# A change to a kernel

A Trainium2 kernel in raw Bass. Each change is traced through the code before it is run; then its result is given, and at the end why.

## The inputs

From the reference program:

~~~python
kernel_name = 'mk_conv_seq_d2_conv_nchw192_914bc8'
~~~

The reference program's inputs, by name, type and shape:

~~~text
x: float32 [8, 192, 64, 64]
L0_conv_ln_w: float32 [192]
L0_conv_ln_b: float32 [192]
L0_conv_in_proj_w: float32 [384, 192]
L0_conv_conv_w: float32 [192, 1, 3, 3]
L0_conv_conv_b: float32 [192]
L0_conv_x_proj_w: float32 [4, 20, 192]
L0_conv_dt_proj_w: float32 [4, 192, 12]
L0_conv_dt_proj_b: float32 [4, 192]
L0_conv_A_log: float32 [4, 192, 4]
L0_conv_Ds: float32 [4, 192]
L0_conv_out_norm_w: float32 [192]
L0_conv_out_norm_b: float32 [192]
L0_conv_out_proj_w: float32 [192, 192]
L1_conv_g_w: float32 [96, 192]
L1_conv_g_b: float32 [96]
L1_conv_theta_w: float32 [96, 192]
L1_conv_theta_b: float32 [96]
L1_conv_phi_w: float32 [96, 192]
L1_conv_phi_b: float32 [96]
L1_conv_W_w: float32 [192, 96]
L1_conv_W_b: float32 [192]
~~~

## The kernel

This version passes the check below. Parts that the changes do not touch are left out, as marked.

~~~python
from contextlib import ExitStack
import numpy as np
import concourse.bass as bass
from concourse import mybir
F32 = mybir.dt.float32
F32R = mybir.dt.float32r
ALU = mybir.AluOpType
ACT = mybir.ActivationFunctionType
AX = mybir.AxisListType
B, C, HH, WW = 8, 192, 64, 64
L = HH * WW
P = 128
R = C - P
NS, RANK, K = 4, 12, 4
O = 96
T = 512
NCH = L // T
RPC = T // WW
NX = RANK + 2 * NS
NT = NS + NS // 2
NP = NT // 2
LO = 32
PW = WW + 2
G = K * NCH
MT = L // P
MP = MT // 2
NU = 4 * NCH
ALOG_MAX = 85.0
V_LNW, V_LNB, V_CB, V_DS, V_ONW, V_ONB, V_WB = 0, 2, 4, 6, 14, 16, 18
V_A, V_TAP, V_TB, V_PB, NV = 20, 44, 62, 63, 64
def build(nc, nb, x, vec, w_in, w_x, w_dt, sel, fold, ident, w_out, w_att, gb, w_w, out):
    xr = x.rearrange("b c h w -> b c (h w)")
    outr = out.rearrange("b c h w -> b c (h w)")
    ctx = ExitStack()
    with ctx:
        def sb(name, shape, dt=F32, where=ctx):
            return where.enter_context(nc.sbuf_tensor(name, shape, dt))
        def sem(name):
            return ctx.enter_context(nc.semaphore(name))
        pad0 = sb("pad0", [P, PW * PW])
        pad1 = sb("pad1", [P, PW * PW])
        gate = sb("gate", [P, 2, L])
# ... lines 43 to 48 left out
        ctx.push(kx)
        vecs = sb("vecs", [P, NV])
        negA = sb("negA", [P, K * NT])
        dsum = sb("dsum", [P, 2])
        eps = sb("eps", [P, 1])
        win0 = sb("win0", [P, 4 * P])
        win1 = sb("win1", [R, 4 * P])
        wx0 = sb("wx0", [P, K * 64])
        wx1 = sb("wx1", [P, K * 64])
        wdt = sb("wdt", [NX + 1, K * 2 * P])
        selr = sb("selr", [64, NT * P], F32R)
        foldw = sb("foldw", [P, R])
        eye = sb("eye", [P, P])
        skip0 = sb("skip0", [P, P])
        skip1 = sb("skip1", [P, R])
        avg = sb("avg", [P, P])
        wo0 = sb("wo0", [P, C])
        wo1 = sb("wo1", [R, C])
        wa0 = sb("wa0", [P, 3 * O])
        wa1 = sb("wa1", [R, 3 * O])
        gbr = sb("gbr", [1, O])
        ww = sb("ww", [O, C])
        ones = sb("ones", [P, P])
        padi = [pad0[:, :].rearrange("p (h w) -> p h w", w=PW), pad1[:, :].rearrange("p (h w) -> p h w", w=PW)]
        Y = [pad0, pad1]
        def chunk(t, c, order, lo=0, hi=P):
            if order == 0:
                return t[lo:hi, bass.ds(c * T, T)].rearrange("p (a b) -> p a b", b=WW)
            return t[lo:hi, 0:L].rearrange("p (h w) -> p w h", w=WW)[:, bass.ds(c * RPC, RPC), :]
        def flat(ap):
            return ap.rearrange("p (a b) -> p a b", b=WW)
        vx = ExitStack()
        gth = sb("gth", [P, MT, O + 1], F32R, where=vx)
        gtl = sb("gtl", [P, MT, O + 1], F32R, where=vx)
        thf = sb("thf", [O, T], where=vx)
        thc = [[sb(f"thc{q}{i}", [O + 1, T], F32R, where=vx) for i in range(2)] for q in range(2)]
        mx = sb("mx", [P, 4, NU // 4], where=vx)
        lnx = ExitStack()
        xa = sb("xa", [P, 2, T], where=lnx)
        xb = sb("xb", [R, 2, T], where=lnx)
        da = sb("da", [P, T], where=lnx)
        db = sb("db", [R, T], where=lnx)
        sqa = sb("sqa", [P, T], where=lnx)
        sqb = sb("sqb", [R, T], where=lnx)
        lnv = sb("lnv", [P, T], where=lnx)
        rstd = sb("rstd", [P, T], where=lnx)
        na = sb("na", [P, T], where=lnx)
        nb_ = sb("nb", [R, T], where=lnx)
        oa = sb("oa", [P, T], where=lnx)
        ob = sb("ob", [R, T], where=lnx)
        yt = sb("yt", [R, 2, T], where=lnx)
        phf = sb("phf", [O, T], where=lnx)
        zs = sb("zs", [P, 2, T], where=lnx)
        cs = sb("cs", [P, 2, T], where=lnx)
        lnx.close()
        aty = ExitStack()
        pf = sb("pf", [P, 2, 2, T], where=aty)
# ... lines 106 to 127 left out
        ps = ctx.enter_context(nc.psum_tensor("ps", [P, 8, T], F32))
        rows = [nc.dram_tensor(f"rows{i}", [NS, T], F32, kind="Internal").ap() for i in range(2)]
        s_load = sem("s_load")
        stage_done = sem("stage_done")
        mark = sem("mark")
        stages = 4
        def barrier(eng, b, n):
            eng.sem_inc(mark, 1)
            eng.drain().then_inc(stage_done, 1)
            eng.wait_ge(stage_done, b * (5 * stages) + (5 * (n + 1) + 5))
            eng.sem_inc(mark, 1)
        S = {n: sem(n) for n in (
            "consts_set", "dsum_set", "borders_set", "scan_set", "att_set", "thc_set", "mx_link",
            "x_loaded0", "x_loaded1", "x_free", "mean_ready", "dev_ready", "sq_ready", "var_ready", "rstd_ready",
            "scaled", "norm_ready", "z_ready", "xc_ready", "zs_ready", "gate_ready", "tap_ready",
            "conv_link", "conv_ready", "cs_ready", "u_ready",
            "xdbl_ready", "xd_ready", "xhi_ready", "xlo_ready", "dtpre_ready", "soft_ready", "res_ready", "sp_ready",
            "dt_ready", "du_ready", "dA_ready", "rows_saved", "b_loaded0", "b_loaded1", "cbc_ready", "dbu_ready", "scan_link",
            "hc_ready", "summed", "y0_added", "y1_added", "zero_h",
            "yt_ready", "mix_link", "gated_ready", "mixed", "x1_ready", "phi_ready", "phf_ready", "phh_ready", "phl_ready",
            "gt_ready", "gth_ready", "gtl_ready",
            "theta_ready", "thf_ready", "thh_ready", "thl_ready", "top_ready", "top_read", "nmx_ready", "shift_ready",
            "thc_ready", "st_ready", "pf_ready", "ph_ready", "pl_ready", "pv_ready", "yraw_ready", "den_ready", "inv_link", "rden_ready",
            "rb_ready", "yn_ready", "wy_ready", "fin_ready", "out_stored")}
        block = ctx.enter_context(nc.Block())
        LOADS = [(vecs[:, :], vec), (win0[:, :], w_in[0:P]), (win1[:, :], w_in[P:C]), (wx0[:, :], w_x[0:P]), (wx1[:, :], w_x[P:2 * P]),
                 (wdt[:, :], w_dt), (foldw[:, :], fold), (eye[:, :], ident), (wo0[:, :], w_out[0:P]), (wo1[:, :], w_out[P:C]),
                 (wa0[:, :], w_att[0:P]), (wa1[:, :], w_att[P:C]), (gbr[:, :], gb), (ww[:, :], w_w), (gate[0:64, 0, 0:12 * P], sel)]
        NL = 16 * len(LOADS)
        def run_chunks(eng, b, body):
            def place(k, n):
                k, n = k + n // NCH, n % NCH
                return (k, n if k < 2 else NCH - 1 - n) if 0 <= k < K else None
            for k in range(K):
                for n in range(NCH):
                    body(k, n % 2, b * G + (k * NCH + n), place(k, n - 1), place(k, n), place(k, n + 1), place(k, n + 2))
        def run_project(eng, step):
            step(-1, 1, "n")
            step(0, 0, "np")
            step(1, 1, "np")
            step(2, 0, "npc")
            with eng.Fori(0, (NCH - 4) // 2) as cc:
                for e in range(2):
                    step(cc * 2 + (3 + e), (3 + e) % 2, "npcu")
            step(NCH - 1, 1, "pcu")
            step(NCH, 0, "cu")
            step(NCH + 1, 1, "cu")
            step(NCH + 2, 0, "u")
        def run_mix(eng, step):
            step(-1, 1, "n")
            step(0, 0, "np")
            with eng.Fori(0, (NCH - 4) // 2) as cc:
                for e in range(2):
                    step(cc * 2 + (1 + e), (1 + e) % 2, "np")
            step(NCH - 3, 1, "np")
            step(NCH - 2, 0, "np")
            step(NCH - 1, 1, "p")
# ... lines 185 to 190 left out
        TOPS = [0] + [2] * 7 + [3] * 6 + [0] * 2
        FIRST_TOP = [sum(TOPS[:m]) for m in range(MP)]
        assert sum(TOPS) == NU
        LAG = 2
        DEN_AT, RB_AT, WY_AT, WR_AT = 3, 4, 7, 9
        @block.sync
        def _(sp):
            for dst, src in LOADS:
                sp.dma_start(dst, src).then_inc(s_load, 16)
            sp.wait_ge(s_load, NL)
            barrier(sp, 0, -1)
            with sp.Fori(0, nb) as b:
                def loads(n):
                    with sp.Fori(0, NCH // 2) as cc:
                        for q in range(2):
                            i = (b * 2 + n) * NCH + cc * 2 + q
                            sp.wait_ge(S["x_free"], i + 1)
                            sl = bass.ds((cc * 2 + q) * T, T)
                            sp.dma_start(xa[:, q, :], xr[b, 0:P, sl]).then_inc(S[f"x_loaded{q}"], 16)
                            sp.dma_start(xb[:, q, :], xr[b, P:C, sl]).then_inc(S[f"x_loaded{q}"], 16)
                loads(0)
                barrier(sp, b, 0)
                def body(k, par, g, before, now, nxt, after):
                    sp.wait_ge(S["xd_ready"], g + 1)
                    sp.wait_ge(S["dbu_ready"], g * NP + 1)
                    sp.dma_start(rows[par], xd[RANK:RANK + NS, :]).then_inc(S["rows_saved"], 16)
                    sp.wait_ge(S["rows_saved"], g * 16 + 32)
                    whole = rows[par].rearrange("n t -> (n t)").unsqueeze(0).to_broadcast([P, NS * T])
                    sp.dma_start(bs[par][:, 0:2, :, :].rearrange("p q e t -> p (q e t)"), whole).then_inc(S[f"b_loaded{par}"], 16)
                    for half in range(2):
                        part = rows[par].rearrange("(e w) t -> w e t", w=2)[half:half + 1].to_broadcast([R, 2, T])
                        sp.dma_start(bs[par][half * R:half * R + R, 2, :, :], part).then_inc(S[f"b_loaded{par}"], 16)
                run_chunks(sp, b, body)
                barrier(sp, b, 1)
                loads(1)
                barrier(sp, b, 2)
                with sp.Fori(0, NCH) as c:
                    sp.wait_ge(S["fin_ready"], (b * NCH + c) * 2 + 4)
                    sl = bass.ds(c * T, T)
                    sp.dma_start(outr[b, 0:P, sl], fa[:, 0, :]).then_inc(S["out_stored"], 16)
                    sp.dma_start(outr[b, P:C, sl], fa[0:R, 1, :]).then_inc(S["out_stored"], 16)
                sp.wait_ge(S["out_stored"], b * (32 * NCH) + (32 * NCH + 32))
                barrier(sp, b, 3)
        @block.tensor
        def _(pe):
            mm = pe.matmul
            barrier(pe, 0, -1)
            def mean_of(bank, a, r, s):
                mm(ps[:, bank, :], avg[:, :], a, start=True, stop=False)
                mm(ps[:, bank, :], avg[0:R, :], r, start=False, stop=True).then_inc(S[s], 1)
            with pe.Fori(0, nb) as b:
                def two(bank, part):
                    w0 = slice(part * P, part * P + P)
                    mm(ps[:, bank, :], win0[:, w0], na[:, :], start=True, stop=False)
                    return mm(ps[:, bank, :], win1[:, w0], nb_[:, :], start=False, stop=True)
                def step(c, par, which):
                    i, j = b * NCH + c, b * NCH + (c + 1)
                    n = (b * 2) * NCH + (c + 1)
                    q = 1 - par
                    if "n" in which:
                        pe.wait_ge(S[f"x_loaded{q}"], (b * 2) * (16 * NCH) + (c + 1 - q) * 16 + 32)
                        mean_of(0, xa[:, q, :], xb[:, q, :], "mean_ready")
                    if "p" in which:
                        pe.wait_ge(S["norm_ready"], i * 2 + 4)
                        pe.wait_ge(S["gate_ready"], i + 1)
                        two(4, 2)
                        two(5, 3).then_inc(S["z_ready"], 1)
                    if "n" in which:
                        pe.wait_ge(S["sq_ready"], n * 2 + 2)
                        mean_of(1, sqa[:, :], sqb[:, :], "var_ready")
                    if "p" in which:
                        pe.wait_ge(S["tap_ready"], i * 2 + 2)
                        two(2, 0)
                        two(3, 1).then_inc(S["xc_ready"], 1)
                run_project(pe, step)
                barrier(pe, b, 0)
                def xdbl(k, c, g):
                    pe.wait_ge(S["xlo_ready"], g + 1)
                    order = k % 2
                    mm(flat(ps[0:64, 0, :]), wx0[:, k * 64:k * 64 + 64], chunk(u[:, 0], c, order), start=True, stop=False,
                       skip_group_check=True)
                    mm(flat(ps[0:64, 0, :]), wx1[:, k * 64:k * 64 + 64], chunk(u[:, 1], c, order), start=False,
                       stop=True, skip_group_check=True).then_inc(S["xdbl_ready"], 1)
# ... lines 274 to 312 left out
                def body(k, par, g, before, now, nxt, after):
                    if after:
                        xdbl(*after, g + 2)
                    if before:
                        sum_rest(*before, g - 1)
                    spread(1, par, g)
                    if after:
                        dtproj(after[0], g + 2)
                    sum_first(*now, g)
                    spread(2, par, g)
                    sum_second(g)
                    if nxt:
                        spread(0, 1 - par, g + 1)
# ... lines 326 to 331 left out
                run_chunks(pe, b, body)
                sum_rest(K - 1, 0, g_0 + G - 1)
                barrier(pe, b, 1)
                i_0 = b * NCH
                def theta_of(xa_, xb_):
                    mm(ps[0:O, 7, :], wa0[:, 0:O], xa_, start=True, stop=False)
                    mm(ps[0:O, 7, :], wa1[:, 0:O], xb_, start=False, stop=True).then_inc(S["theta_ready"], 1)
                def top(j, i, par, t, m, bank):
                    if j == 0:
                        pe.wait_ge(S["thh_ready"], i + 1)
                    pe.wait_ge(S["top_read"], i * NU + (j + 1))
                    mm(ps[:, bank, :], thc[par][0][0:O, t * P:(t + 1) * P], phh[0:O, bass.ds(m * T, T)],
                       start=True, stop=True).then_inc(S["top_ready"], 1)
                def early_top(c, t):
                    m = c - 1
                    if t == 0:
                        pe.wait_ge(S["phh_ready"], i_0 + c)
                        pe.wait_ge(S["thh_ready"], i_0 + 1)
                    pe.wait_ge(S["top_read"], i_0 * NU + m * 4 + (t + 1))
                    mm(ps[:, 6 + t % 2, :], thc[0][0][0:O, t * P:(t + 1) * P], phh[0:O, bass.ds(m * T, T)],
                       start=True, stop=True).then_inc(S["top_ready"], 1)
                def step(c, par, which):
                    i, j = b * NCH + c, b * NCH + (c + 1)
                    n = (b * 2 + 1) * NCH + (c + 1)
                    q = 1 - par
                    if "n" in which:
                        pe.wait_ge(S["yt_ready"], j + 1)
                        mean_of(0, pad0[:, bass.ds((c + 1) * T, T)], yt[:, q, :], "mean_ready")
                    if "p" in which:
                        pe.wait_ge(S["gated_ready"], i * 2 + 4)
                        for bank, lo, hi in ((2, 0, P), (3, P, C)):
                            mm(ps[0:hi - lo, bank, :], wo0[:, lo:hi], oa[:, :], start=True, stop=False)
                            m = mm(ps[0:hi - lo, bank, :], wo1[:, lo:hi], ob[:, :], start=False, stop=True)
                        m.then_inc(S["mixed"], 1)
                    if "n" in which:
                        pe.wait_ge(S["sq_ready"], n * 2 + 2)
                        mean_of(1, sqa[:, :], sqb[:, :], "var_ready")
                    early = "p" in which and not (isinstance(c, int) and c == 0)
                    if early:
                        early_top(c, 0)
                        early_top(c, 1)
                    if "p" in which:
                        pe.wait_ge(S["x1_ready"], i * 2 + 2)
                        pe.wait_ge(S["phl_ready"], i + 1)
                        mm(ps[0:O, 4, :], wa0[:, O:2 * O], na[:, :], start=True, stop=False)
                        mm(ps[0:O, 4, :], wa1[:, O:2 * O], nb_[:, :], start=False, stop=True)\
                            .then_inc(S["phi_ready"], 1)
                        if not early:
                            theta_of(na[:, :], nb_[:, :])
                        pe.wait_ge(S["gtl_ready"], i + 1)
                        for t in range(T // P):
                            dst = ps[:, 5, t * P:t * P + O]
                            mm(dst, na[:, t * P:(t + 1) * P], wa0[:, 2 * O:3 * O], start=True, stop=False)
                            mm(dst, nb_[:, t * P:(t + 1) * P], wa1[:, 2 * O:3 * O], start=False, stop=False)
                            m = mm(dst, ones[0:1, :], gbr[:, :], start=False, stop=True)
                        m.then_inc(S["gt_ready"], 1)
                    if early:
                        early_top(c, 2)
                        early_top(c, 3)
                run_mix(pe, step)
                barrier(pe, b, 2)
                def theta(c, i, before):
                    if before:
                        pe.wait_ge(S["fin_ready"], i * 2 - 2)
                    theta_of(pad0[:, bass.ds(c * T, T)], pad1[0:R, bass.ds(c * T, T)])
                def shift(i):
# ... lines 398 to 488 left out
        def _(act):
            A = act.activation
            act.preload_act_table_set("natural_log_exp_and_others")
            act.wait_ge(s_load, NL)
            A(selr[:, :], gate[0:64, 0, NT * P:2 * NT * P], ACT.Copy)
            act.wait_ge(S["consts_set"], 1)
            A(negA[:, :], negA[:, :], ACT.Exp).then_inc(S["consts_set"], 1)
            barrier(act, 0, -1)
            with act.Fori(0, nb) as b:
                def squares(n):
                    act.wait_ge(S["dev_ready"], n * 2 + 2)
                    A(sqa[:, :], da[:, :], ACT.Square).then_inc(S["sq_ready"], 1)
                    A(sqb[:, :], db[:, :], ACT.Square).then_inc(S["sq_ready"], 1)
                def deviation(n):
                    act.wait_ge(S["var_ready"], n + 1)
                    A(lnv[:, :], ps[:, 1, :], ACT.Ln, bias=eps[:, :]).then_inc(S["rstd_ready"], 1)
                    act.wait_ge(S["rstd_ready"], n * 2 + 1)
                    A(rstd[:, :], lnv[:, :], ACT.Exp, scale=-0.5).then_inc(S["rstd_ready"], 1)
                def sigmoid(dst, src, name, at):
                    A(dst, src, ACT.Exp, scale=-1.0).then_inc(S[name], 1)
                    act.wait_ge(S[name], at + 1)
                    A(dst, dst, ACT.Ln, bias=1.0).then_inc(S[name], 1)
                    act.wait_ge(S[name], at + 2)
                    A(dst, dst, ACT.Exp, scale=-1.0).then_inc(S[name], 1)
                def step(c, par, which):
                    i, j = b * NCH + c, b * NCH + (c + 1)
                    n = (b * 2) * NCH + (c + 1)
                    if "n" in which:
                        squares(n)
                    if "u" in which:
                        w = b * NCH + (c - 3)
                        act.wait_ge(S["conv_ready"], w * 2 + 2)
                        act.wait_ge(S["u_ready"], w + 1)
                        sigmoid(cs[:, :, :], u[:, :, bass.ds((c - 3) * T, T)], "cs_ready", w * 3)
                    if "p" in which:
                        act.wait_ge(S["z_ready"], i + 1)
                        act.wait_ge(S["gate_ready"], i + 1)
                        sigmoid(zs[:, :, :], ps[:, 4:6, :], "zs_ready", i * 3)
                    if "n" in which:
                        deviation(n)
                    if "p" in which:
                        act.wait_ge(S["xc_ready"], i + 1)
                        for r in range(2):
                            A(padi[r][:, bass.ds(c * RPC + 1, RPC), 1:1 + WW], flat(ps[:, 2 + r, :]), ACT.Copy)
                        for r in range(2):
                            A(u[:, r, bass.ds(c * T, T)], ps[:, 2 + r, :], ACT.Identity,
                              bias=vecs[:, V_CB + r:V_CB + r + 1],
                              scale=vecs[:, V_TAP + 9 * r + 4:V_TAP + 9 * r + 5]).then_inc(S["tap_ready"], 1)
                run_project(act, step)
                barrier(act, b, 0)
# ... lines 539 to 571 left out
                def body(k, par, g, before, now, nxt, after):
                    s = g * NP
                    decay(k, 1, 0, s + 1, par, g)
                    if after:
                        copy_xd(g + 2)
                    decay(k, 1, 1, s + 1, par, g)
                    if before:
                        add_y1(*before, g - 1)
                    decay(k, 2, 0, s + 2, par, g)
                    if after:
                        soft_abs(g + 2)
                    decay(k, 2, 1, s + 2, par, g)
                    if after:
                        soft_exp(g + 2)
                    if nxt:
                        decay(nxt[0], 0, 0, s + 3, 1 - par, g + 1)
                        decay(nxt[0], 0, 1, s + 3, 1 - par, g + 1)
                    if after:
                        copy_high(par, g + 2)
                        soft_log(par, g + 2)
                    add_y0(*now, g)
# ... lines 593 to 608 left out
                def split_theta(i, par):
                    act.wait_ge(S["theta_ready"], i + 1)
                    A(thf[:, :], ps[0:O, 7, :], ACT.Identity, bias=vecs[0:O, V_TB:V_TB + 1])\
                        .then_inc(S["thf_ready"], 1)
                    act.wait_ge(S["thf_ready"], i + 1)
                    A(thc[par][0][0:O, :], thf[:, :], ACT.Copy).then_inc(S["thh_ready"], 1)
                def copy_rem(c, q):
                    A(yt[:, q, :], pad1[R:P, bass.ds(c * T, T)], ACT.Copy).then_inc(S["yt_ready"], 1)
                def step(c, par, which):
                    i, j = b * NCH + c, b * NCH + (c + 1)
                    n = (b * 2 + 1) * NCH + (c + 1)
                    if "n" in which:
                        squares(n)
                        deviation(n)
                    if "p" in which:
                        act.wait_ge(S["x1_ready"], i * 2 + 2)
                        A(pad0[:, bass.ds(c * T, T)], na[:, :], ACT.Copy)
                        A(pad1[0:R, bass.ds(c * T, T)], nb_[:, :], ACT.Copy)
                        act.wait_ge(S["phi_ready"], i + 1)
                        A(phf[:, :], ps[0:O, 4, :], ACT.Identity, bias=vecs[0:O, V_PB:V_PB + 1])\
                            .then_inc(S["phf_ready"], 1)
                        act.wait_ge(S["phf_ready"], i + 1)
                        A(phh[0:O, bass.ds(c * T, T)], phf[:, :], ACT.Copy).then_inc(S["phh_ready"], 1)
                        if not isinstance(c, int) or c + 2 < NCH:
                            copy_rem(c + 2, par)
                        act.wait_ge(S["gt_ready"], i + 1)
                        A(gth[:, bass.ds(c * 4, 4), 0:O], ps[:, 5, :].rearrange("p (t n) -> p t n", n=P)[:, :, 0:O],
                          ACT.Copy).then_inc(S["gth_ready"], 1)
                        act.wait_ge(S["phl_ready"], i + 2)
                        if isinstance(c, int) and c == 0:
                            split_theta(i, 0)
# ... lines 640 to 643 left out
                def take_shift(i, par):
                    act.wait_ge(S["thl_ready"], i + 1)
                    act.wait_ge(S["shift_ready"], i + 1)
                    A(thc[par][0][O:O + 1, :], ps[O:O + 1, 7, :], ACT.Copy).then_inc(S["thc_ready"], 1)
                def read_sum(i):
                    act.wait_ge(S["pv_ready"], i * MP + (MP + 2))
                    act.wait_ge(S["yn_ready"], i + 1)
                    A(yraw[:, :], ps[0:O + 1, 4, :], ACT.Copy).then_inc(S["yraw_ready"], 1)
                i_0 = b * NCH
                def attend(c, par, before, nxt):
                    i = i_0 + c
                    for mp in range(MP):
# ... lines 656 to 667 left out
                        act.wait_ge(S["pv_ready"], s + 1)
                        A(ph[:, mp % 2, :, :], pf[:, mp % 2, :, :], ACT.Copy).then_inc(S["ph_ready"], 1)
                act.wait_ge(S["thc_set"], b * 2 + 2)
                take_shift(i_0, 0)
                run_attend(act, attend)
                read_sum(i_0 + (NCH - 1))
                barrier(act, b, 3)
        @block.gpsimd
        def _(pool):
            pool.wait_ge(s_load, NL)
            pool.memset(avg[:, :], 1.0 / C)
            pool.memset(ones[:, :], 1.0)
            pool.memset(eps[:, :], 1e-5)
            barrier(pool, 0, -1)
            with pool.Fori(0, nb) as b:
                for t in padi:
                    for edge in (t[:, 0:1, :], t[:, PW - 1:PW, :], t[:, 1:PW - 1, 0:1], t[:, 1:PW - 1, PW - 1:PW]):
                        m = pool.memset(edge, 0.0)
                        m.then_inc(S["borders_set"], 1)
                def step(c, par, which):
                    j = b * NCH + (c + 1)
                    if "u" in which:
                        w = b * NCH + (c - 3)
                        pool.wait_ge(S["cs_ready"], w * 3 + 3)
                        sl = bass.ds((c - 3) * T, T)
                        pool.tensor_tensor(u[:, :, sl], u[:, :, sl], cs[:, :, :], ALU.mult).then_inc(S["u_ready"], 1)
                    if "n" in which:
                        pool.wait_ge(S["scaled"], j * 2 + 2)
                        if "p" in which:
                            pool.wait_ge(S["xc_ready"], j)
                        pool.sem_inc(mark, 1)
                        pool.tensor_scalar(na[:, :], da[:, :], vecs[:, V_LNW:V_LNW + 1], vecs[:, V_LNB:V_LNB + 1],
                                           ALU.mult, ALU.add).then_inc(S["norm_ready"], 1)
                        pool.tensor_scalar(nb_[:, :], db[:, :], vecs[0:R, V_LNW + 1:V_LNW + 2],
                                           vecs[0:R, V_LNB + 1:V_LNB + 2], ALU.mult, ALU.add)\
                            .then_inc(S["norm_ready"], 1)
                run_project(pool, step)
                barrier(pool, b, 0)
                def residue(par, g):
                    pool.wait_ge(S["res_ready"], g + 1)
# ... lines 708 to 716 left out
                def drive(q, s, par, g):
                    if q == 0:
                        pool.wait_ge(S[f"b_loaded{par}"], (g - par) * 24 + 48)
                    pool.wait_ge(S["scan_link"], s * 2 + 2)
                    r = 0 if 2 * q < NS else 1
                    pool.tensor_tensor(dbu[:, q, :, :], bs[par][:, q, :, :],
                                       du[:, r:r + 1, :].to_broadcast([P, 2, T]), ALU.mult).then_inc(S["dbu_ready"], 1)
                def body(k, par, g, before, now, nxt, after):
                    if nxt:
                        residue(1 - par, g + 1)
                        times_u(*nxt, 1 - par, g + 1)
                        for q in range(NP):
                            drive(q, (g + 1) * NP + q, 1 - par, g + 1)
                g_0 = b * G
                residue(0, g_0)
                times_u(0, 0, 0, g_0)
                for q in range(NP):
                    drive(q, g_0 * NP + q, 0, g_0)
                run_chunks(pool, b, body)
                barrier(pool, b, 1)
                for n, (t, v) in enumerate(((phh[O:O + 1, :], 1.0), (phl[O:O + 1, :], 0.0), (gth[:, :, O:O + 1], 1.0),
                                            (gtl[:, :, O:O + 1], 0.0))):
                    pool.memset(t.bitcast(F32), v).then_inc(S["att_set"], 1)
                    pool.wait_ge(S["att_set"], b * 4 + (n + 1))
                    pool.sem_inc(mark, 1)
                barrier(pool, b, 2)
                barrier(pool, b, 3)
        @block.vector
        def _(dve):
            TT, TS, STT = dve.tensor_tensor, dve.tensor_scalar, dve.scalar_tensor_tensor
            dve.wait_ge(s_load, NL)
            TS(negA[:, :], vecs[:, V_A:V_A + K * NT], ALOG_MAX, None, ALU.min).then_inc(S["consts_set"], 1)
            for r in range(2):
                dve.tensor_reduce(dsum[:, r:r + 1], vecs[:, V_DS + 4 * r:V_DS + 4 * r + 4], AX.X, ALU.add)\
                    .then_inc(S["dsum_set"], 1)
            dve.wait_ge(S["dsum_set"], 2)
            TS(skip0[:, :], eye[:, :], dsum[:, 0:1], None, ALU.mult)
            TS(skip1[R:P, :], eye[R:P, R:P], dsum[R:P, 1:2], None, ALU.mult)
            dve.wait_ge(S["consts_set"], 2)
            TS(negA[:, :], negA[:, :], -1.0, None, ALU.mult)
            for name, n in (("x_free", 2), ("fin_ready", 2), ("gated_ready", 2), ("norm_ready", 2), ("gate_ready", 1), ("tap_ready", 2), ("u_ready", 1),
# ... lines 758 to 766 left out
            with dve.Fori(0, nb) as b:
                def deviate(n, srca, srcb):
                    dve.wait_ge(S["mean_ready"], n + 1)
                    TT(da[:, :], srca, ps[:, 0, :], ALU.subtract).then_inc(S["dev_ready"], 1)
                    TT(db[:, :], srcb, ps[0:R, 0, :], ALU.subtract).then_inc(S["dev_ready"], 1)
                FIRST_TAPS = 7
                def convolve(c, part):
# ... lines 774 to 784 left out
                def step(c, par, which):
                    i, j = b * NCH + c, b * NCH + (c + 1)
                    n = (b * 2) * NCH + (c + 1)
                    q = 1 - par
                    if "n" in which:
                        dve.wait_ge(S["norm_ready"], j * 2 + 2)
                        deviate(n, xa[:, q, :], xb[:, q, :])
                        dve.wait_ge(S["dev_ready"], n * 2 + 2)
                        dve.sem_inc(S["x_free"], 1)
                    if "c" in which:
                        dve.wait_ge(S["borders_set"], b * 8 + 8)
                        if isinstance(c, int) and c > NCH:
                            dve.wait_ge(S["tap_ready"], (b * NCH + (c - 2)) * 2 + 4)
                        else:
                            dve.wait_ge(S["tap_ready"], (b * NCH + (c - 1)) * 2 + 4)
                        convolve(c - 2, 0)
                    if "n" in which:
                        dve.wait_ge(S["rstd_ready"], n * 2 + 2)
                        TT(da[:, :], da[:, :], rstd[:, :], ALU.mult).then_inc(S["scaled"], 1)
                        TT(db[:, :], db[:, :], rstd[0:R, :], ALU.mult).then_inc(S["scaled"], 1)
                    if "p" in which:
                        dve.wait_ge(S["zs_ready"], i * 3 + 3)
                        TT(gate[:, :, bass.ds(c * T, T)], ps[:, 4:6, :], zs[:, :, :], ALU.mult)\
                            .then_inc(S["gate_ready"], 1)
                    if "c" in which:
                        convolve(c - 2, 1)
# ... lines 811 to 815 left out
                dve.sem_inc(S["scan_set"], 1)
# ... lines 817 to 820 left out
                def residue(g):
                    dve.wait_ge(S["soft_ready"], g * 4 + 3)
                    STT(ze[:, :, :], ze[:, :, :], -1.0, za[:, :, :], ALU.add, ALU.subtract).then_inc(S["res_ready"], 1)
                def softplus(par, g):
                    dve.wait_ge(S["sp_ready"], g + 1)
# ... lines 826 to 841 left out
                def body(k, par, g, before, now, nxt, after):
                    for q in range(NP):
                        s = g * NP + q
                        scans(k, q, s)
                        times_c(q, s)
                        if q == 0 and nxt:
                            softplus(1 - par, g + 1)
                    if after:
                        low_half(par, g + 2)
                        residue(g + 2)
                    if nxt and nxt[0] != k:
                        end = T - 1 if nxt[0] < 2 else 0
                        dve.wait_ge(S["hc_ready"], g * NP + (NP + 3))
                        dve.sem_inc(mark, 1)
                        dve.memset(h[:, :, end:end + 1], 0.0).then_inc(S["zero_h"], 1)
                        dve.wait_ge(S["zero_h"], b * (K + 1) + (k + 3))
                        dve.sem_inc(mark, 1)
# ... lines 859 to 866 left out
                i_0 = b * NCH
                dve.memset(mx[:, :, 0:1], -3.0e38).then_inc(S["mx_link"], 1)
                def low_theta(i, par):
                    dve.wait_ge(S["thh_ready"], i + 1)
                    TT(thc[par][1][0:O, :], thf[:, :], thc[par][0][0:O, :].bitcast(F32), ALU.subtract)\
                        .then_inc(S["thl_ready"], 1)
                def early_top(m, t, col, bank):
                    dve.wait_ge(S["top_ready"], i_0 * NU + m * 4 + (t + 1))
                    dve.tensor_reduce(mx[:, t, col:col + 1], ps[:, bank, :], AX.X, ALU.max).then_inc(S["top_read"], 1)
                def step(c, par, which):
                    i, j = b * NCH + c, b * NCH + (c + 1)
                    n = (b * 2 + 1) * NCH + (c + 1)
                    if "n" in which:
                        dve.wait_ge(S["gated_ready"], j * 2 + 2)
                        deviate(n, pad0[:, bass.ds((c + 1) * T, T)], yt[:, 1 - par, :])
                    if "p" in which:
                        dve.wait_ge(S["mixed"], i + 1)
                        dve.wait_ge(S[f"x_loaded{par}"], (b * 2 + 1) * (16 * NCH) + (c - par) * 16 + 32)
                        dve.wait_ge(S["gtl_ready"], i + 1)
                        TT(na[:, :], ps[:, 2, :], xa[:, par, :], ALU.add).then_inc(S["x1_ready"], 1)
                        TT(nb_[:, :], ps[0:R, 3, :], xb[:, par, :], ALU.add).then_inc(S["x1_ready"], 1)
                        dve.wait_ge(S["x1_ready"], i * 2 + 2)
                        dve.sem_inc(S["x_free"], 1)
                        early = not (isinstance(c, int) and c == 0)
                        if early:
                            early_top(c - 1, 0, 1 + par, 6)
                            early_top(c - 1, 1, 1 + par, 7)
                    if "n" in which:
                        dve.wait_ge(S["rstd_ready"], n * 2 + 2)
                        at = j * 4
                        link(TT(da[:, :], da[:, :], rstd[:, :], ALU.mult), "mix_link", at + 1)
                        link(TT(db[:, :], db[:, :], rstd[0:R, :], ALU.mult), "mix_link", at + 2)
                        link(TS(da[:, :], da[:, :], vecs[:, V_ONW:V_ONW + 1], vecs[:, V_ONB:V_ONB + 1],
                                ALU.mult, ALU.add), "mix_link", at + 3)
                        link(TS(db[:, :], db[:, :], vecs[0:R, V_ONW + 1:V_ONW + 2], vecs[0:R, V_ONB + 1:V_ONB + 2],
                                ALU.mult, ALU.add), "mix_link", at + 4)
                        sl = bass.ds((c + 1) * T, T)
                        TT(oa[:, :], da[:, :], gate[:, 0, sl], ALU.mult).then_inc(S["gated_ready"], 1)
                        TT(ob[:, :], db[:, :], gate[0:R, 1, sl], ALU.mult).then_inc(S["gated_ready"], 1)
                    if "p" in which:
                        sl = bass.ds(c * T, T)
                        dve.wait_ge(S["phh_ready"], i + 1)
                        TT(phl[0:O, sl], phf[:, :], phh[0:O, sl].bitcast(F32), ALU.subtract)\
                            .then_inc(S["phl_ready"], 1)
                        dve.wait_ge(S["gth_ready"], i + 1)
                        gs = bass.ds(c * 4, 4)
                        TT(gtl[:, gs, 0:O], ps[:, 5, :].rearrange("p (t n) -> p t n", n=P)[:, :, 0:O],
                           gth[:, gs, 0:O].bitcast(F32), ALU.subtract).then_inc(S["gtl_ready"], 1)
                        if early:
                            early_top(c - 1, 2, 1 + par, 6)
                            early_top(c - 1, 3, 1 + par, 7)
                            dve.wait_ge(S["top_read"], i_0 * NU + c * 4 + 2)
                            dve.wait_ge(S["mx_link"], i_0 + c)
                            TT(mx[:, :, 0:1], mx[:, :, 0:1], mx[:, :, 1 + par:2 + par], ALU.max)\
                                .then_inc(S["mx_link"], 1)
                        else:
                            low_theta(i, 0)
                run_mix(dve, step)
                barrier(dve, b, 2)
                def top(j, i):
                    dve.wait_ge(S["top_ready"], i * NU + (j + 1))
                    t, m = j // (NU // 4), j % (NU // 4)
                    dve.tensor_reduce(mx[:, t, m:m + 1], ps[:, 5 + j % 2, :], AX.X, ALU.max)\
                        .then_inc(S["top_read"], 1)
                def negate(i, first=False):
                    dve.wait_ge(S["top_read"], i * NU + NU + 2)
                    if first:
                        dve.wait_ge(S["mx_link"], i + NCH)
                        dve.tensor_reduce(nmx[:, :], mx[:, :, 0:4], AX.X, ALU.max, negate=True)\
                            .then_inc(S["nmx_ready"], 1)
# ... lines 937 to 994 left out
def kernel(x, L0_conv_ln_w, L0_conv_ln_b, L0_conv_in_proj_w, L0_conv_conv_w, L0_conv_conv_b, L0_conv_x_proj_w,
# ... lines 996 to 1000 left out
    vec = np.zeros((P, NV), np.float32)
# ... lines 1002 to 1008 left out
    ds, al, cw = f(L0_conv_Ds), f(L0_conv_A_log), f(L0_conv_conv_w).reshape(C, 9)
# ... lines 1010 to 1019 left out
    w_in = np.concatenate([wi[:, :P], rem2(wi[:, :C]), wi[:, C:C + P], rem2(wi[:, C:])], 1)
    xp, dp, db = f(L0_conv_x_proj_w), f(L0_conv_dt_proj_w), f(L0_conv_dt_proj_b)
    w_x = np.zeros((2 * P, K * 64), np.float32)
    w_dt = np.zeros((NX + 1, K * 2 * P), np.float32)
    for k in range(K):
        w_x[:C, 64 * k:64 * k + NX] = w_x[:C, 64 * k + LO:64 * k + LO + NX] = xp[k].T
        both = np.concatenate([dp[k].T, np.zeros((2 * NS, C), np.float32), db[k][None]], 0)
        w_dt[:, 2 * k * P:(2 * k + 1) * P], w_dt[:, (2 * k + 1) * P:(2 * k + 2) * P] = both[:, :P], rem2(both)
    sel = np.zeros((64, 2 * NT, P), np.float32)
# ... lines 1029 to 1044 left out
    aps = [nc.dram_tensor(n, a.shape, F32, kind="ExternalInput").ap() for n, a in arrays.items()]
    res = nc.dram_tensor("out", [_nb, C, HH, WW], F32, kind="ExternalOutput").ap()
# ... lines 1047 to 1051 left out
~~~

## The check

Each version is built for the chip and then run in the instruction-level simulator with its race detector on. The run must end, and the outputs must be finite and agree with the reference within bounds. A version can fail by a data race, a semaphore race, a deadlock, NaN or inf, wrong values, a read of memory that it has not written, or a refusal by the build. The simulator fills memory that was never written with NaN and refuses most reads of bytes that still belong to an earlier tile. The race detector takes semaphore waits and drains, with what follows from them, as order. Queue order serves between TensorE's matmuls and transposes, except in the row-tile case below; on another engine it does not order a compute instruction's write after an earlier compute instruction's read, whatever the distance. It also counts as data races, when nothing orders them, two engines on one PSUM bank and 32-partition quadrant, reads included; two matmuls from different row tiles of one tiling mode into one bank and quadrant; and two Pool instructions in which different Q7 cores both read or both write the same 16 partitions, the cores being counted from each operand's start partition. A wait on an engine's compute instruction covers its earlier compute instructions. Most reads of SBUF or PSUM bytes last written under another tensor's name are refused, padding included.

## Change 1, to the kernel above

~~~diff
--- before.py
+++ after.py
@@ -52,7 +52,7 @@
         dsum = sb("dsum", [P, 2])
         eps = sb("eps", [P, 1])
         win0 = sb("win0", [P, 4 * P])
-        win1 = sb("win1", [R, 4 * P])
+        win1 = sb("win1", [P, 4 * P])
         wx0 = sb("wx0", [P, K * 64])
         wx1 = sb("wx1", [P, K * 64])
         wdt = sb("wdt", [NX + 1, K * 2 * P])
@@ -62,11 +62,10 @@
         skip0 = sb("skip0", [P, P])
         skip1 = sb("skip1", [P, R])
         avg = sb("avg", [P, P])
-        wo0 = sb("wo0", [P, C])
-        wo1 = sb("wo1", [R, C])
+        wo0 = sb("wo0", [P, 2 * P])
+        wo1 = sb("wo1", [P, 2 * P])
         wa0 = sb("wa0", [P, 3 * O])
-        wa1 = sb("wa1", [R, 3 * O])
-        gbr = sb("gbr", [1, O])
+        wa1 = sb("wa1", [P, 3 * O])
         ww = sb("ww", [O, C])
         ones = sb("ones", [P, P])
         padi = [pad0[:, :].rearrange("p (h w) -> p h w", w=PW), pad1[:, :].rearrange("p (h w) -> p h w", w=PW)]
@@ -85,18 +84,18 @@
         mx = sb("mx", [P, 4, NU // 4], where=vx)
         lnx = ExitStack()
         xa = sb("xa", [P, 2, T], where=lnx)
-        xb = sb("xb", [R, 2, T], where=lnx)
+        xb = sb("xb", [P, 2, T], where=lnx)
         da = sb("da", [P, T], where=lnx)
         db = sb("db", [R, T], where=lnx)
         sqa = sb("sqa", [P, T], where=lnx)
-        sqb = sb("sqb", [R, T], where=lnx)
+        sqb = sb("sqb", [P, T], where=lnx)
         lnv = sb("lnv", [P, T], where=lnx)
         rstd = sb("rstd", [P, T], where=lnx)
         na = sb("na", [P, T], where=lnx)
-        nb_ = sb("nb", [R, T], where=lnx)
+        nb_ = sb("nb", [P, T], where=lnx)
         oa = sb("oa", [P, T], where=lnx)
-        ob = sb("ob", [R, T], where=lnx)
-        yt = sb("yt", [R, 2, T], where=lnx)
+        ob = sb("ob", [P, T], where=lnx)
+        yt = sb("yt", [P, 2, T], where=lnx)
         phf = sb("phf", [O, T], where=lnx)
         zs = sb("zs", [P, 2, T], where=lnx)
         cs = sb("cs", [P, 2, T], where=lnx)
@@ -137,7 +136,7 @@
             eng.wait_ge(stage_done, b * (5 * stages) + (5 * (n + 1) + 5))
             eng.sem_inc(mark, 1)
         S = {n: sem(n) for n in (
-            "consts_set", "dsum_set", "borders_set", "scan_set", "att_set", "thc_set", "mx_link",
+            "pads_set", "rows_zero", "row_one", "consts_set", "dsum_set", "borders_set", "scan_set", "att_set", "thc_set", "mx_link",
             "x_loaded0", "x_loaded1", "x_free", "mean_ready", "dev_ready", "sq_ready", "var_ready", "rstd_ready",
             "scaled", "norm_ready", "z_ready", "xc_ready", "zs_ready", "gate_ready", "tap_ready",
             "conv_link", "conv_ready", "cs_ready", "u_ready",
@@ -150,10 +149,11 @@
             "thc_ready", "st_ready", "pf_ready", "ph_ready", "pl_ready", "pv_ready", "yraw_ready", "den_ready", "inv_link", "rden_ready",
             "rb_ready", "yn_ready", "wy_ready", "fin_ready", "out_stored")}
         block = ctx.enter_context(nc.Block())
-        LOADS = [(vecs[:, :], vec), (win0[:, :], w_in[0:P]), (win1[:, :], w_in[P:C]), (wx0[:, :], w_x[0:P]), (wx1[:, :], w_x[P:2 * P]),
-                 (wdt[:, :], w_dt), (foldw[:, :], fold), (eye[:, :], ident), (wo0[:, :], w_out[0:P]), (wo1[:, :], w_out[P:C]),
-                 (wa0[:, :], w_att[0:P]), (wa1[:, :], w_att[P:C]), (gbr[:, :], gb), (ww[:, :], w_w), (gate[0:64, 0, 0:12 * P], sel)]
-        NL = 16 * len(LOADS)
+        LOADS = [(vecs[:, :], vec), (win0[:, :], w_in[0:P]), (win1[0:R, :], w_in[P:C]), (wx0[:, :], w_x[0:P]), (wx1[:, :], w_x[P:2 * P]),
+                 (wdt[:, :], w_dt), (foldw[:, :], fold), (eye[:, :], ident), (wo0[:, 0:C], w_out[0:P]), (wo1[0:R, 0:C], w_out[P:C]),
+                 (wa0[:, :], w_att[0:P]), (wa1[0:R, :], w_att[P:C]), (ww[:, :], w_w), (gate[0:64, 0, 0:12 * P], sel)]
+        LATE = [(wa1[R:R + 1, 2 * O:3 * O], gb)]
+        NL = 16 * (len(LOADS) + len(LATE))
         def run_chunks(eng, b, body):
             def place(k, n):
                 k, n = k + n // NCH, n % NCH
@@ -197,6 +197,9 @@
         def _(sp):
             for dst, src in LOADS:
                 sp.dma_start(dst, src).then_inc(s_load, 16)
+            sp.wait_ge(S["pads_set"], 1)
+            for dst, src in LATE:
+                sp.dma_start(dst, src).then_inc(s_load, 16)
             sp.wait_ge(s_load, NL)
             barrier(sp, 0, -1)
             with sp.Fori(0, nb) as b:
@@ -207,7 +210,7 @@
                             sp.wait_ge(S["x_free"], i + 1)
                             sl = bass.ds((cc * 2 + q) * T, T)
                             sp.dma_start(xa[:, q, :], xr[b, 0:P, sl]).then_inc(S[f"x_loaded{q}"], 16)
-                            sp.dma_start(xb[:, q, :], xr[b, P:C, sl]).then_inc(S[f"x_loaded{q}"], 16)
+                            sp.dma_start(xb[0:R, q, :], xr[b, P:C, sl]).then_inc(S[f"x_loaded{q}"], 16)
                 loads(0)
                 barrier(sp, b, 0)
                 def body(k, par, g, before, now, nxt, after):
@@ -237,7 +240,7 @@
             barrier(pe, 0, -1)
             def mean_of(bank, a, r, s):
                 mm(ps[:, bank, :], avg[:, :], a, start=True, stop=False)
-                mm(ps[:, bank, :], avg[0:R, :], r, start=False, stop=True).then_inc(S[s], 1)
+                mm(ps[:, bank, :], avg[:, :], r, start=False, stop=True).then_inc(S[s], 1)
             with pe.Fori(0, nb) as b:
                 def two(bank, part):
                     w0 = slice(part * P, part * P + P)
@@ -262,6 +265,8 @@
                         pe.wait_ge(S["tap_ready"], i * 2 + 2)
                         two(2, 0)
                         two(3, 1).then_inc(S["xc_ready"], 1)
+                pe.wait_ge(S["rows_zero"], b * 8 + 3)
+                pe.wait_ge(S["row_one"], b * 2 + 1)
                 run_project(pe, step)
                 barrier(pe, b, 0)
                 def xdbl(k, c, g):
@@ -335,7 +340,7 @@
                 i_0 = b * NCH
                 def theta_of(xa_, xb_):
                     mm(ps[0:O, 7, :], wa0[:, 0:O], xa_, start=True, stop=False)
-                    mm(ps[0:O, 7, :], wa1[:, 0:O], xb_, start=False, stop=True).then_inc(S["theta_ready"], 1)
+                    mm(ps[0:O, 7, :], wa1[0:R, 0:O], xb_, start=False, stop=True).then_inc(S["theta_ready"], 1)
                 def top(j, i, par, t, m, bank):
                     if j == 0:
                         pe.wait_ge(S["thh_ready"], i + 1)
@@ -359,9 +364,9 @@
                         mean_of(0, pad0[:, bass.ds((c + 1) * T, T)], yt[:, q, :], "mean_ready")
                     if "p" in which:
                         pe.wait_ge(S["gated_ready"], i * 2 + 4)
-                        for bank, lo, hi in ((2, 0, P), (3, P, C)):
-                            mm(ps[0:hi - lo, bank, :], wo0[:, lo:hi], oa[:, :], start=True, stop=False)
-                            m = mm(ps[0:hi - lo, bank, :], wo1[:, lo:hi], ob[:, :], start=False, stop=True)
+                        for bank, lo, hi in ((2, 0, P), (3, P, 2 * P)):
+                            mm(ps[:, bank, :], wo0[:, lo:hi], oa[:, :], start=True, stop=False)
+                            m = mm(ps[:, bank, :], wo1[:, lo:hi], ob[:, :], start=False, stop=True)
                         m.then_inc(S["mixed"], 1)
                     if "n" in which:
                         pe.wait_ge(S["sq_ready"], n * 2 + 2)
@@ -373,21 +378,22 @@
                     if "p" in which:
                         pe.wait_ge(S["x1_ready"], i * 2 + 2)
                         pe.wait_ge(S["phl_ready"], i + 1)
-                        mm(ps[0:O, 4, :], wa0[:, O:2 * O], na[:, :], start=True, stop=False)
-                        mm(ps[0:O, 4, :], wa1[:, O:2 * O], nb_[:, :], start=False, stop=True)\
+                        mm(ps[:, 4, :], wa0[:, O:O + P], na[:, :], start=True, stop=False)
+                        mm(ps[:, 4, :], wa1[:, O:O + P], nb_[:, :], start=False, stop=True)\
                             .then_inc(S["phi_ready"], 1)
                         if not early:
-                            theta_of(na[:, :], nb_[:, :])
+                            theta_of(na[:, :], nb_[0:R, :])
                         pe.wait_ge(S["gtl_ready"], i + 1)
                         for t in range(T // P):
                             dst = ps[:, 5, t * P:t * P + O]
                             mm(dst, na[:, t * P:(t + 1) * P], wa0[:, 2 * O:3 * O], start=True, stop=False)
-                            mm(dst, nb_[:, t * P:(t + 1) * P], wa1[:, 2 * O:3 * O], start=False, stop=False)
-                            m = mm(dst, ones[0:1, :], gbr[:, :], start=False, stop=True)
+                            m = mm(dst, nb_[:, t * P:(t + 1) * P], wa1[:, 2 * O:3 * O], start=False, stop=True)
                         m.then_inc(S["gt_ready"], 1)
                     if early:
                         early_top(c, 2)
                         early_top(c, 3)
+                pe.wait_ge(S["rows_zero"], b * 8 + 8)
+                pe.wait_ge(S["row_one"], b * 2 + 2)
                 run_mix(pe, step)
                 barrier(pe, b, 2)
                 def theta(c, i, before):
@@ -498,7 +504,7 @@
                 def squares(n):
                     act.wait_ge(S["dev_ready"], n * 2 + 2)
                     A(sqa[:, :], da[:, :], ACT.Square).then_inc(S["sq_ready"], 1)
-                    A(sqb[:, :], db[:, :], ACT.Square).then_inc(S["sq_ready"], 1)
+                    A(sqb[0:R, :], db[:, :], ACT.Square).then_inc(S["sq_ready"], 1)
                 def deviation(n):
                     act.wait_ge(S["var_ready"], n + 1)
                     A(lnv[:, :], ps[:, 1, :], ACT.Ln, bias=eps[:, :]).then_inc(S["rstd_ready"], 1)
@@ -613,7 +619,7 @@
                     act.wait_ge(S["thf_ready"], i + 1)
                     A(thc[par][0][0:O, :], thf[:, :], ACT.Copy).then_inc(S["thh_ready"], 1)
                 def copy_rem(c, q):
-                    A(yt[:, q, :], pad1[R:P, bass.ds(c * T, T)], ACT.Copy).then_inc(S["yt_ready"], 1)
+                    A(yt[0:R, q, :], pad1[R:P, bass.ds(c * T, T)], ACT.Copy).then_inc(S["yt_ready"], 1)
                 def step(c, par, which):
                     i, j = b * NCH + c, b * NCH + (c + 1)
                     n = (b * 2 + 1) * NCH + (c + 1)
@@ -623,7 +629,7 @@
                     if "p" in which:
                         act.wait_ge(S["x1_ready"], i * 2 + 2)
                         A(pad0[:, bass.ds(c * T, T)], na[:, :], ACT.Copy)
-                        A(pad1[0:R, bass.ds(c * T, T)], nb_[:, :], ACT.Copy)
+                        A(pad1[0:R, bass.ds(c * T, T)], nb_[0:R, :], ACT.Copy)
                         act.wait_ge(S["phi_ready"], i + 1)
                         A(phf[:, :], ps[0:O, 4, :], ACT.Identity, bias=vecs[0:O, V_PB:V_PB + 1])\
                             .then_inc(S["phf_ready"], 1)
@@ -674,12 +680,22 @@
                 barrier(act, b, 3)
         @block.gpsimd
         def _(pool):
+            for t in (win1[R:P, :], wo1[R:P, :], wo0[:, C:2 * P], wo1[0:R, C:2 * P], wa1[R:P, :]):
+                m = pool.memset(t, 0.0)
+            m.then_inc(S["pads_set"], 1)
             pool.wait_ge(s_load, NL)
             pool.memset(avg[:, :], 1.0 / C)
             pool.memset(ones[:, :], 1.0)
             pool.memset(eps[:, :], 1e-5)
             barrier(pool, 0, -1)
+            def zero_rows(n, tiles):
+                for t in tiles:
+                    pool.memset(t, 0.0).then_inc(S["rows_zero"], 1)
+                pool.wait_ge(S["rows_zero"], n)
+                pool.sem_inc(mark, 1)
+                pool.memset(nb_[R:R + 1, :], 1.0).then_inc(S["row_one"], 1)
             with pool.Fori(0, nb) as b:
+                zero_rows(b * 8 + 3, (xb[R:P, :, :], sqb[R:P, :], nb_[R:P, :]))
                 for t in padi:
                     for edge in (t[:, 0:1, :], t[:, PW - 1:PW, :], t[:, 1:PW - 1, 0:1], t[:, 1:PW - 1, PW - 1:PW]):
                         m = pool.memset(edge, 0.0)
@@ -698,7 +714,7 @@
                         pool.sem_inc(mark, 1)
                         pool.tensor_scalar(na[:, :], da[:, :], vecs[:, V_LNW:V_LNW + 1], vecs[:, V_LNB:V_LNB + 1],
                                            ALU.mult, ALU.add).then_inc(S["norm_ready"], 1)
-                        pool.tensor_scalar(nb_[:, :], db[:, :], vecs[0:R, V_LNW + 1:V_LNW + 2],
+                        pool.tensor_scalar(nb_[0:R, :], db[:, :], vecs[0:R, V_LNW + 1:V_LNW + 2],
                                            vecs[0:R, V_LNB + 1:V_LNB + 2], ALU.mult, ALU.add)\
                             .then_inc(S["norm_ready"], 1)
                 run_project(pool, step)
@@ -734,6 +750,7 @@
                     drive(q, g_0 * NP + q, 0, g_0)
                 run_chunks(pool, b, body)
                 barrier(pool, b, 1)
+                zero_rows(b * 8 + 8, (yt[R:P, :, :], sqb[R:P, :], nb_[R:P, :], ob[R:P, :], xb[R:P, :, :]))
                 for n, (t, v) in enumerate(((phh[O:O + 1, :], 1.0), (phl[O:O + 1, :], 0.0), (gth[:, :, O:O + 1], 1.0),
                                             (gtl[:, :, O:O + 1], 0.0))):
                     pool.memset(t.bitcast(F32), v).then_inc(S["att_set"], 1)
@@ -788,7 +805,7 @@
                     q = 1 - par
                     if "n" in which:
                         dve.wait_ge(S["norm_ready"], j * 2 + 2)
-                        deviate(n, xa[:, q, :], xb[:, q, :])
+                        deviate(n, xa[:, q, :], xb[0:R, q, :])
                         dve.wait_ge(S["dev_ready"], n * 2 + 2)
                         dve.sem_inc(S["x_free"], 1)
                     if "c" in which:
@@ -878,13 +895,13 @@
                     n = (b * 2 + 1) * NCH + (c + 1)
                     if "n" in which:
                         dve.wait_ge(S["gated_ready"], j * 2 + 2)
-                        deviate(n, pad0[:, bass.ds((c + 1) * T, T)], yt[:, 1 - par, :])
+                        deviate(n, pad0[:, bass.ds((c + 1) * T, T)], yt[0:R, 1 - par, :])
                     if "p" in which:
                         dve.wait_ge(S["mixed"], i + 1)
                         dve.wait_ge(S[f"x_loaded{par}"], (b * 2 + 1) * (16 * NCH) + (c - par) * 16 + 32)
                         dve.wait_ge(S["gtl_ready"], i + 1)
                         TT(na[:, :], ps[:, 2, :], xa[:, par, :], ALU.add).then_inc(S["x1_ready"], 1)
-                        TT(nb_[:, :], ps[0:R, 3, :], xb[:, par, :], ALU.add).then_inc(S["x1_ready"], 1)
+                        TT(nb_[0:R, :], ps[0:R, 3, :], xb[0:R, par, :], ALU.add).then_inc(S["x1_ready"], 1)
                         dve.wait_ge(S["x1_ready"], i * 2 + 2)
                         dve.sem_inc(S["x_free"], 1)
                         early = not (isinstance(c, int) and c == 0)
@@ -902,7 +919,7 @@
                                 ALU.mult, ALU.add), "mix_link", at + 4)
                         sl = bass.ds((c + 1) * T, T)
                         TT(oa[:, :], da[:, :], gate[:, 0, sl], ALU.mult).then_inc(S["gated_ready"], 1)
-                        TT(ob[:, :], db[:, :], gate[0:R, 1, sl], ALU.mult).then_inc(S["gated_ready"], 1)
+                        TT(ob[0:R, :], db[:, :], gate[0:R, 1, sl], ALU.mult).then_inc(S["gated_ready"], 1)
                     if "p" in which:
                         sl = bass.ds(c * T, T)
                         dve.wait_ge(S["phh_ready"], i + 1)
~~~

### Trace

1. Hunks in order.
- `win1`, `wo1`, `wa1` grow to 128 partitions; `wo0`, `wo1` to 256 columns; `gbr` goes.
- `xb`, `sqb`, `nb_`, `ob`, `yt` grow to 128 partitions.
- New semaphores `pads_set`, `rows_zero`, `row_one`.
- LOADS write sub-ranges; `gb` moves to `LATE`, into `wa1[64:65, 192:288]`; NL = 16 × (14 + 1) = 240 as before.
- SP waits on `pads_set` before the late DMA; the `xb` load goes to `[0:R]`.
- PE: `mean_of` contracts over 128 rows; waits on `rows_zero`, `row_one` before both stages; `theta_of` uses `wa1[0:R]`; banks 3 and 4 get 128 output partitions; the bias matmul goes.
- ACT: `sqb`, `yt`, `nb_` sliced to `[0:R]`.
- Pool: five pad memsets, `zero_rows` twice per batch, `nb_[0:R]`.
- DVE: `xb`, `yt`, `nb_`, `ob` sliced to `[0:R]`.

2. Space. An allocation reserves its bytes on all partitions whatever its row count, so the partition growth costs nothing. `wo0`, `wo1` add 2 × 64 × 4 = 512 B, `gbr` frees 384 B: net 128 B. The total cannot be formed, lines 43 to 48 and 106 to 127 being left out.

3. Pad memsets against the early loads. Do they overlap? `win1[R:P]` against the load `win1[0:R]`; `wo1[R:P, :]` and `wo1[0:R, C:2P]` against `wo1[0:R, 0:C]`; `wo0[:, 192:256]` against `wo0[:, 0:192]`; `wa1[R:P]` against `wa1[0:R]`. All byte ranges are disjoint. The late DMA overwrites `wa1` row 64; `sp.wait_ge(S["pads_set"], 1)` follows the increment on the fifth memset, that of `wa1[R:P, :]`. PE reads all of these after `barrier(pe, 0, -1)`, which includes the Pool drain and SP's `wait_ge(s_load, NL)`. Shape: `gb` formerly filled `[1, O]`, the new target is one row of 96 columns. The wait for 240 is met only when all 15 DMAs are complete.

4. The Q7-core rule among the pad memsets. Counting from each operand's start partition, a memset starting at 64 has core 0 on partitions 64–79, core 3 on 112–127. The third memset, `wo0[:, C:2 * P]`, starts at 0 and has core 4 on 64–79. So memsets 1, 2 and 5 write partitions 64–79 by core 0, memset 3 writes them by core 4, with no wait between them. The tensors differ (`win1`, `wo1`, `wa1` against `wo0`), so no byte is shared. The stated rule speaks of "the same 16 partitions" and not of the same bytes. The hazard that the Trainium skill, "GPSIMD Engine Reference", describes is stale data where one core reads what another wrote, which needs shared bytes. On the wording of the check, though, memsets 2 and 3 are adjacent, both write, and use different cores on partitions 64–127. This stays open.

5. Does the passing code bound that reading? Its Pool operands: `na[:, :]` and `nb_[0:R]` start at 0, border memsets start at 0, so the cores agree. The `att_set` loop writes `phh[96:97]`, `phl[96:97]` (core 0 on partition 96), then `gth[:, :, 96:97]`, `gtl` (core 6 on partition 96), all different tensors. After every one stands `pool.wait_ge(S["att_set"], b * 4 + (n + 1))`. Pool has no data reason to wait between memsets of four separate tensors. Those waits are what a partition-wide rule demands: between n = 1 and n = 2, and after n = 3 is harmless. This supports the reading that different tensors do count. The new five-memset loop has no such wait: only `m.then_inc(S["pads_set"], 1)` on the last. `win1[R:P]` and `wo1[R:P]` (core 0 on 64–79) then `wo0[:, C:2P]` (core 4 on 64–79) are unordered on every schedule, before any barrier.

6. `zero_rows`, first call, b = 0. Three memsets starting at 64 bring `rows_zero` to 3; `pool.wait_ge(S["rows_zero"], 3)` orders them before the row-64 memset of 1.0 into `nb_`, closing that write-after-write. Next on Pool come the border memsets, `t[:, 0:1, :]`, start 0, with partition 64 written by core 4. The `nb_[R:R + 1]` memset wrote partition 64 by core 0, and Pool does not wait on `row_one`. That is a second pair of the same kind as step 5.

7. Second call. Five memsets bring the count to 3 + 5 = 8, matching `b * 8 + 8`; for b = 1 the values are 11 and 16; `row_one` reaches 1, 2, 3, 4 against waits `b * 2 + 1`, `b * 2 + 2`. Counts agree, single incrementing engine, and barriers separate the calls. After it `phh[96:97]` is written by core 0 on 96–111, while the zeroing used core 2 there, but the `rows_zero` wait lies between. Row 64 of `nb_` (core 0) is followed by `gth[:]` (core 4) only after the `att_set` waits, which cover earlier Pool instructions.

8. Aliasing. The `lnx` tensors share bytes with later stages; the first call follows `barrier(pool, b - 1, 3)` or the initial one, the second `barrier(pool, b, 1)`. Rows 64–127 read by PE in the project stage: `xb`, `sqb`, `nb_`, all zeroed. In the mix stage: `yt`, `sqb`, `ob`, `nb_`, all zeroed. SP, ACT and DVE touch only `[0:R]` of these, disjoint from the memsets. The first `copy_rem` calls and the attend stage's call of `theta` are in left-out lines; the printed `theta` passes `pad1[0:R]` against `wa1[0:R, 0:O]`, 64 rows each.

9. Values. `mean_of`: zero rows times 1/C add nothing. `two`: `nb_` row 64 = 1 meets `win1` row 64 = 0. Bank 3: columns 192–255 of `wo0`, `wo1` are zero, DVE reads `ps[0:R, 3]`. Bank 4: columns 96–223; output partitions 0–95 use `wa1` row 64 columns 96–191, zero; partitions 96–127 hold finite unused values. Bank 5: `nb_` as stationary operand, row 64 of ones times `gb`, reproduces the bias.

10. PSUM. Banks 3 and 4 gain upper quadrants. Bank 3's readers and bank 4's reader `phf` are ordered by the unchanged `mixed`, `x1_ready`, `phi_ready`, `phl_ready` waits; no printed engine uses the added quadrants in that stage. The later `mm(ps[0:O, 7])` pair keeps rows starting at 0 as before.

11. Weighing. Counts, aliasing and arithmetic close. What remains is the Pool core rule: memsets starting at partition 64 next to memsets starting at 0 with no wait, first in the pad loop (`wo1[R:P, :]` then `wo0[:, C:2 * P]`), again between `nb_[R:R + 1]` and the border memsets. If the rule is partition-wide, as its wording and the `att_set` waits indicate, the first pair is certain on every schedule at the very start. If it needs shared bytes, the version should pass. The forecast is a data race reported at the pad memsets.

Verdict before the run: it fails with a data race (chance of passing: 27 in 100).

### Result

The version failed with a data race.

~~~text
RaceCondition: Serialization hazard (Pool instruction with Q7 core 0 writing SBUF partitions 64-79 then Pool instruction with Q7 core 4 writing SBUF partitions 64-79): the earlier instruction is Pool instruction #6 and engine Pool is only synchronized with Pool instructions through #4 when the current instruction issues; two Q7 cores both reading, or both writing, the same 16 SBUF partitions at the same time can corrupt data and hang the Pool engine (seen on trn2 hardware). Make the Pool engine wait for the earlier instruction's completion before it issues the current one.
Earlier instruction:
I-8182 :  PL Memset out=[dt.float32@wo1_set+16384:[[256, 64], [1, 256]]] mode=Const constant=0 
Current instruction:
I-8183 :  PL Memset out=[dt.float32@wo0_set+192:[[256, 128], [1, 64]]] mode=Const constant=0 
~~~

## Trying a fix

Step 5 found it: the message's #6 is `wo1[R:P, :]` (core 0), I-8183 is `wo0[:, C:2 * P]` (core 4), both writing partitions 64-79 unordered. Step 6's `nb_[R:R + 1, :]` before the borders is the same slip. Both changes of start partition need a wait.

~~~diff
--- before.py
+++ after.py
@@ -681,7 +681,11 @@
         @block.gpsimd
         def _(pool):
-            for t in (win1[R:P, :], wo1[R:P, :], wo0[:, C:2 * P], wo1[0:R, C:2 * P], wa1[R:P, :]):
+            for t in (win1[R:P, :], wo1[R:P, :], wa1[R:P, :]):
                 m = pool.memset(t, 0.0)
             m.then_inc(S["pads_set"], 1)
+            pool.wait_ge(S["pads_set"], 1)
+            pool.sem_inc(mark, 1)
+            for t in (wo0[:, C:2 * P], wo1[0:R, C:2 * P]):
+                pool.memset(t, 0.0)
             pool.wait_ge(s_load, NL)
             pool.memset(avg[:, :], 1.0 / C)
@@ -697,4 +701,6 @@
             with pool.Fori(0, nb) as b:
                 zero_rows(b * 8 + 3, (xb[R:P, :, :], sqb[R:P, :], nb_[R:P, :]))
+                pool.wait_ge(S["row_one"], b * 2 + 1)
+                pool.sem_inc(mark, 1)
                 for t in padi:
                     for edge in (t[:, 0:1, :], t[:, PW - 1:PW, :], t[:, 1:PW - 1, 0:1], t[:, 1:PW - 1, PW - 1:PW]):
~~~

The pads starting at 64 finish before those starting at 0, which join `avg`, `ones` and `eps` on the same cores. The late DMA still waits for `wa1`; the initial barrier's drain covers the rest. `row_one` counts 1, 3 match `b * 2 + 1`, and the second call's next memset keeps to other partitions. No tensor or increment of a waited semaphore is added. The main risk is a fault in left-out lines that this one hid. Chance of passing: 80 in 100.

The patched version passed the check.

The run confirms that the patched version, not run on a chip, passes the check. It cures the fault: each new wait stands where Pool turns from starts at 64 to starts at 0. Moving `wa1[R:P, :]` ahead of the two pads starting at 0 also removes the unordered turn from `wo0[:, C:2 * P]` (core 4) back to `wa1[R:P, :]` (core 0), which the text of the try does not name. No run tested the `row_one` wait alone. Given up is any overlap of the two pad memsets starting at 0 with the three starting at 64, and of the border memsets with that of `nb_[R:R + 1, :]`; the widened contractions stay. The printed lines show no further place to mend.

## Why change 1 failed

The deciding rule comes from the check: Q7 cores are counted from each operand's start partition, and two different cores that both read or both write the same 16 partitions, with nothing ordering them, need no shared byte to be a hazard. On trn2 this has been seen to corrupt data and hang the engine. Before the change, `avg`, `ones`, `eps` and the borders all started at 0, and the `att_set` loop waited after each memset.

The trace in hindsight. Steps 4 and 5 decided it: step 4 named the adjacent memsets, and step 5 inferred from the `att_set` waits that separate tensors count. The message settles the doubt of steps 4 and 11: shared bytes are not needed. The second pair, found in step 6, is ordered in the patched version by a wait on `row_one`; its failure alone was not run. Steps 8 and 10 rested partly on left-out lines, namely the first `copy_rem` calls and other users of banks 3 and 4.

To carry over. When a change adds or moves Pool compute instructions, compute the Q7 core per 16 partitions from each operand's start partition and compare with the earlier Pool instructions that no wait or drain has yet ordered before it. Where different cores both read or both write the same 16 partitions, put a Pool wait between the two instructions, even for different tensors.
